# Prologue order of the query-bias load, its transpose and the first weight-bank copies on the scalar, tensor and vector engines

A Trainium2 kernel in raw Bass, reviewed for correctness before it was run.

## The reference

~~~python
import numpy as np
import jax
import jax.numpy as jnp
def _softmax(x, axis=-1):
    return jax.nn.softmax(x, axis=axis)
def _gelu(x):
    return jax.nn.gelu(x, approximate=True)
def _silu(x):
    return jax.nn.silu(x)
def _sigmoid(x):
    return jax.nn.sigmoid(x)
def _layernorm(x, axis=-1, eps=1e-05):
    m = jnp.mean(x, axis=axis, keepdims=True)
    v = jnp.var(x, axis=axis, keepdims=True)
    return (x - m) / jnp.sqrt(v + eps)
def _scatter_add(tgt, idx, src, axis=0):
    return tgt.at[idx].add(src)
def _segment_sum(src, seg, n):
    return jax.ops.segment_sum(src, seg, n)
kernel_name = 'mk_xattn_seq_d1_seqx_r8_e6c2ed'
def setup_inputs(seed: int=0):
    np.random.seed(seed)
    _w = jnp.asarray
    def _rec_inputs():
        import jax
        import jax.numpy as jnp
        _rk = jax.random.key(seed)
        x = -0.0002928 + 1 * jax.random.normal(jax.random.fold_in(_rk, 1), (16, 100, 128), jnp.float32)
        _lenS = 100 - jax.random.randint(jax.random.fold_in(_rk, 7), (16,), 0, max(1, 100 // 4) + 1, jnp.int32)
        _lenS2 = 1444 - jax.random.randint(jax.random.fold_in(_rk, 8), (16,), 0, max(1, 1444 // 4) + 1, jnp.int32)
        _ctx_1024P = jax.random.normal(jax.random.fold_in(_rk, 11), (16, 16, 128), jnp.float32)
        _ctx_1024c = jax.random.dirichlet(jax.random.fold_in(_rk, 511), 0.3 * jnp.ones((16,), jnp.float32), (16, 1444))
        _ctx_1024t = jnp.einsum('bsk,bkd->bsd', _ctx_1024c, _ctx_1024P)
        _ctx_1024t = _ctx_1024t * jax.lax.rsqrt(jnp.mean(jnp.square(_ctx_1024t)) + 1e-12) * 0.953939
        ctx_1024 = -1.39393e-06 + 0.999914 * (_ctx_1024t + 0.3 * jax.random.normal(jax.random.fold_in(_rk, 611), (16, 1444, 128), jnp.float32))
        return (x, ctx_1024)
    x, ctx_1024 = _rec_inputs()
    def _L0_xattn_setup():
        import jax, jax.numpy as jnp
        import numpy as np
        B, L, D_E = (2, 256, 128)
        H, D_Q = (16, 64)
        EPS = 1e-05
        key = jax.random.key(seed)
        ks = jax.random.split(key, 12)
        s_in = 1.0 / np.sqrt(D_E)
        s_mid = 1.0 / np.sqrt(H * D_Q)
        return {'pre_q': jax.random.normal(ks[0], (B, L, D_E), jnp.float32), 'pre_k': jax.random.normal(ks[1], (B, L, D_E), jnp.float32), 'Wq': jax.random.normal(ks[2], (D_E, H * D_Q), jnp.float32) * s_in, 'bq': jnp.zeros((H * D_Q,), jnp.float32), 'Wk': jax.random.normal(ks[3], (D_E, H * D_Q), jnp.float32) * s_in, 'bk': jnp.zeros((H * D_Q,), jnp.float32), 'Wv': jax.random.normal(ks[4], (D_E, H * D_Q), jnp.float32) * s_in, 'bv': jnp.zeros((H * D_Q,), jnp.float32), 'Wo': jax.random.normal(ks[5], (H * D_Q, D_E), jnp.float32) * s_mid, 'bo': jnp.zeros((D_E,), jnp.float32), 'gamma': jnp.ones((D_E,), jnp.float32), 'beta': jnp.zeros((D_E,), jnp.float32)}
    _L0_xattn_all = _L0_xattn_setup()
    _L0_xattn_in = {k: v for k, v in _L0_xattn_all.items() if k in ('Wq', 'bq', 'Wk', 'bk', 'Wv', 'bv', 'Wo', 'bo', 'gamma', 'beta')}
    del _L0_xattn_all
    return {'x': x, 'ctx_1024': ctx_1024, 'L0_xattn_Wq': _L0_xattn_in['Wq'], 'L0_xattn_bq': _L0_xattn_in['bq'], 'L0_xattn_Wk': _L0_xattn_in['Wk'], 'L0_xattn_bk': _L0_xattn_in['bk'], 'L0_xattn_Wv': _L0_xattn_in['Wv'], 'L0_xattn_bv': _L0_xattn_in['bv'], 'L0_xattn_Wo': _L0_xattn_in['Wo'], 'L0_xattn_bo': _L0_xattn_in['bo'], 'L0_xattn_gamma': _L0_xattn_in['gamma'], 'L0_xattn_beta': _L0_xattn_in['beta']}
def reference(x, ctx_1024, L0_xattn_Wq, L0_xattn_bq, L0_xattn_Wk, L0_xattn_bk, L0_xattn_Wv, L0_xattn_bv, L0_xattn_Wo, L0_xattn_bo, L0_xattn_gamma, L0_xattn_beta):
    import jax
    import jax.numpy as jnp
    def _L0_xattn_ref(pre_q, pre_k, Wq, bq, Wk, bk, Wv, bv, Wo, bo, gamma, beta):
        import jax, jax.numpy as jnp
        import numpy as np
        B, L, D_E = (2, 256, 128)
        H, D_Q = (16, 64)
        EPS = 1e-05
        b, ql, _ = pre_q.shape
        kl = pre_k.shape[1]
        q = (pre_q @ Wq + bq).reshape(b, ql, H, D_Q)
        k = (pre_k @ Wk + bk).reshape(b, kl, H, D_Q)
        v = (pre_k @ Wv + bv).reshape(b, kl, H, D_Q)
        scores = jnp.einsum('bqhd,bkhd->bhqk', q, k) / jnp.sqrt(jnp.float32(D_Q))
        attn = jax.nn.softmax(scores, axis=-1)
        ctx = jnp.einsum('bhqk,bkhd->bqhd', attn, v).reshape(b, ql, H * D_Q)
        out = ctx @ Wo + bo
        x = pre_q + out
        mu = jnp.mean(x, axis=-1, keepdims=True)
        var = jnp.mean(jnp.square(x - mu), axis=-1, keepdims=True)
        return (x - mu) * jax.lax.rsqrt(var + EPS) * gamma + beta
    x = _L0_xattn_ref(x, ctx_1024, L0_xattn_Wq, L0_xattn_bq, L0_xattn_Wk, L0_xattn_bk, L0_xattn_Wv, L0_xattn_bv, L0_xattn_Wo, L0_xattn_bo, L0_xattn_gamma, L0_xattn_beta)
    return x
_drawn_inputs = setup_inputs
def setup_inputs(seed=0):
    import zlib
    import numpy as np
    out = dict(_drawn_inputs(seed))
    spreads = {'L0_xattn_bq': (0.0, 0.417),
     'L0_xattn_bk': (0.0, 0.8),
     'L0_xattn_bv': (0.0, 0.1),
     'L0_xattn_bo': (0.0, 0.1),
     'L0_xattn_gamma': (1.0, 0.2),
     'L0_xattn_beta': (0.0, 0.1)}
    factors = {}
    for name, (base, spread) in spreads.items():
        noise = np.random.default_rng([zlib.crc32(name.encode()), seed]).standard_normal(out[name].shape)
        drawn = base * np.exp(spread * noise) if base else spread * noise
        out[name] = jnp.asarray(drawn.astype(out[name].dtype))
    for name, factor in factors.items():
        out[name] = (out[name] * factor).astype(out[name].dtype)
    return out
~~~

## The kernel before

This version passed the check below.

Parts that the change does not touch are left out, as marked.

~~~python
from contextlib import ExitStack
import concourse.bass as bass
from concourse import mybir
ALU = mybir.AluOpType
ACT = mybir.ActivationFunctionType
AX = mybir.AxisListType
F32 = mybir.dt.float32
F16 = mybir.dt.float16
BF16 = mybir.dt.bfloat16
P = 128
HEAD_DIM = 64
EPS = 1e-5
C_RANGE = 2.0 ** 5
C_SUM_RANGE = 2.0 ** 12
AX_RANGE = 2.0 ** 14
O_PART = 2.0 ** -5
P_RANGE = 2.0 ** 14
C_LEAST = 1e-30
NEVER = -1e30
def cross_attention_kernel(nc, x, ctx_in, Wq, bq, Wk, bk, Wv, bv, Wo, bo, gamma, beta, out):
    B, QL, D = x.shape
    KL = ctx_in.shape[1]
    H = Wq.shape[1] // HEAD_DIM
    D_H = H * HEAD_DIM
    PAIRS = H // 2
    ROWS = H * QL
    KT = -(-KL // P)
    KTAIL = KL - (KT - 1) * P
    assert 3 * KTAIL <= P and B % 2 == 0
    WHOLE, HALF = divmod(ROWS, P)
    assert HALF == P // 2 and WHOLE % 2 == 0
    IN_PAIR = 2 * WHOLE + 1
    MIXED = WHOLE
    UNITS = WHOLE + 1
    RESULTS = WHOLE // 2 + 1
    N = IN_PAIR * (B // 2)
    KEYW = 482
    LASTW = KL - 2 * KEYW
    SCOREW = 3 * KEYW
    LAG = 4
    FIRST_PARTS = 2
    PTS = 3
    FIRST_TILES = 9
    LOS = 3
    LOADS = 6
    TG = 4
    NT = KT // TG
    HG = 4
    NG = H // HG
    XG = 4
    NX = B // XG
    RING = 8
    P32S = 2
    UNSCALES = 4
    SCALE = float(HEAD_DIM) ** -0.5
    G_AT = 1
    G_AT_FIRST = 4
    LOAD_AT = 1
    STORE_AT = 2
    CHI_AT = (4, 6, 7)
    FIN_AT = 6
    SUM_AT = (5, 8)
    TOTAL_AT = 9
    SUMS = 2
    CT_HI_AT = 7
    CT_LO_AT = 8
    CT_LO_AT_FIRST = 9
    ROWS_AT = 9
    BACK_AT = 10
    TOP_AT = 11
# ... lines 71 to 112 left out
    with ExitStack() as es:
        def sb(name, shape, dt=F32):
            return es.enter_context(nc.sbuf_tensor(name, shape, dt))
        def sem(name):
            return es.enter_context(nc.semaphore(name))
# ... lines 118 to 126 left out
        c_raw = sb("c_raw", [P, 2, KT, D])
        ident = sb("ident", [P, P])
        ident_part = sb("ident_part", [P, 3, P], BF16)
        early_sb = sb("early_sb", [P, 4, PAIRS, P])
        w_t = [early_sb[:, i] for i in range(3)]
        bv_wide = early_sb[:, 3]
        a16 = early_sb[:, 0:2].rearrange("p i c e -> p (i c e)").bitcast(F16).rearrange(
            "p (h i d) -> p h i d", i=2, d=P)
        x16 = early_sb[:, 2:4].rearrange("p i c e -> p (i c e)").bitcast(F16)[:, 0:2 * B * QL].rearrange(
            "p (b i q) -> p b i q", i=2, q=QL)
        late_sb = sb("late_sb", [P, PAIRS, P])
        wo_sb = late_sb
        z, zn, zg, y = [late_sb[0:QL, 2 * i:2 * i + 2, :] for i in range(4)]
        bv_sb = sb("bv_sb", [P, PAIRS])
        ax_parts = sb("ax_parts", [P, 2, NG])
        ax_max = sb("ax_max", [P, 2], BF16)
# ... lines 143 to 175 left out
        p32 = sb("p32", [P, P32S, SCOREW])
        bq_rows = sb("bq_rows", [PAIRS, P])
        bq_pairs = sb("bq_pairs", [P, PAIRS, 2])
        nmax = sb("nmax", [P, RING])
        psums = sb("psums", [P, RING])
# ... lines 181 to 191 left out
        ps = es.enter_context(nc.psum_tensor("ps", [P, 8, 512], F32))
        O_BANK, JOB_BANK = 6, 7
# ... lines 194 to 198 left out
        s_c = [sem(f"context_loaded{i}") for i in range(2)]
        s_bq = sem("bq_loaded")
        s_bqt = sem("bq_turned")
        s_bqp = sem("bq_pairs_ready")
        s_bvl = sem("bv_loaded")
# ... lines 204 to 282 left out
        J_A, J_B, J_X = 4, 6, 8
        J_G = J_X + 1
        J_V0, J_V1, J_M0, J_M1, J_M2, J_M3, J_X1, J_X2, J_X3, J_R = range(J_G + NG, J_G + NG + 10)
        N_PRO = J_R + 1
        J_M = (J_M0, J_M1, J_M2, J_M3)
        A_JOBS = (J_A, J_A + 1, J_B, J_B + 1)
        BANKS = {J_X: 0, J_B: O_BANK, J_B + 1: JOB_BANK, J_G: 1, J_G + 1: 2, J_G + 2: 3, J_G + 3: 4,
                 J_V0: O_BANK, J_V1: O_BANK, J_M2: O_BANK, J_M3: O_BANK}
        BY_SCALAR = [1, 3, J_A, J_A + 1, J_B, J_B + 1, J_V1, J_M2]
        BY_VECTOR = [k for k in range(N_PRO) if k not in BY_SCALAR]
        ONCE = {0: (J_V0,), 1: (J_V1, J_M0), 2: (J_M1, J_M2), 3: (J_M3,), 8: (J_X1,), 9: (J_X2,), 10: (J_X3,), 17: (J_R,)}
        FIRST_TOP = 3
        X_SUM_AT = (9, 10)
        AX_TOTAL_AT = 11
        AX_AT = 12
        A16_AT = 13
        X16_AT = 18
        M_SUM_AT = (11, 12)
        M_TOTAL_AT = 17
        MTOP_AT = MIXED + TOP_AT
        M16_AT = MTOP_AT + 1
        RESIDUALS = 2
        WARM_UP = 12
        SUM_ORDER = [("a", 0, 0), ("a", 0, 1), ("context", 1, 0), ("context", 1, 1)]
# ... lines 307 to 315 left out
        def job_bank(k):
            return ps[:, BANKS.get(k, k if k < J_X else JOB_BANK), :]
        def every_other(g):
            first = g // 2 * 2 * HG + g % 2
# ... lines 320 to 415 left out
        def _(pe):
# ... lines 417 to 432 left out
                return mm
            def project_out_16(bank, heads):
                for h in heads:
                    rows = slice(QL * h, QL * (h + 1))
                    for i, j in ((0, 0), (1, 0), (0, 1)):
                        mm = pe.matmul(bank[:, 0:QL], m16[:, h, j, :], o16[:, i, rows], start=(h == 0 and i == j),
                                       stop=(h == H - 1 and j == 1))
                return mm
            def project_queries_16(bank, b, g):
                for c in range(HG):
                    for a_part, x_part in ((0, 0), (1, 0), (0, 1)):
                        mm = pe.matmul(bank[:, c * QL:(c + 1) * QL], a16[:, HG * g + c, a_part, :], x16[:, b, x_part, :],
                                       start=(a_part + x_part == 0), stop=(x_part == 1))
                return mm
            def project_out(bank, par, heads):
                for h in heads:
                    mm = pe.matmul(bank[0:QL, 0:P], o_t[:, par, h * QL:(h + 1) * QL], m_sb[:, h, :],
                                   start=(h == 0), stop=(h == H - 1), skip_group_check=True)
                return mm
            def transpose_weights(i, half, k):
                bank = take(k)
                pe.wait_ge(s_w[i][half], 16)
                for c in range(4):
                    col = (4 * half + c) * P
                    mm = pe.transpose(bank[:, c * P:(c + 1) * P], w_raw[i][:, col:col + P], ident[:, :])
                mm.then_inc(s_fill, 1)
            def transpose_x(g, k):
                bank = take(k)
                pe.wait_ge(s_x[0 if g == 0 else 1], 16)
                for c in range(XG):
                    mm = pe.transpose(bank[:, c * QL:(c + 1) * QL], x_sb[:, XG * g + c, :], ident[0:QL, 0:QL])
                return mm
            def head_products_by_two(lhs, rhs, g, k):
                even, odd = take(k), take(k + 1)
                for c in range(HG):
                    h = 2 * HG * (g // 2) + 2 * c
                    first = pe.matmul(even[:, c * P:(c + 1) * P], lhs[half_rows(h), h // 2, :],
                                      rhs[half_rows(h), h // 2, :], start=True, stop=True)
                    second = pe.matmul(odd[:, c * P:(c + 1) * P], lhs[half_rows(h + 1), h // 2, :],
                                       rhs[half_rows(h + 1), h // 2, :], start=True, stop=True)
                first.then_inc(s_fill, 1)
                second.then_inc(s_fill, 1)
            def head_products(lhs, rhs, g, k):
                bank = take(k)
                for c, h in enumerate(range(H)[every_other(g)]):
                    mm = pe.matmul(bank[:, c * P:(c + 1) * P], lhs[half_rows(h), h // 2, :],
                                   rhs[half_rows(h), h // 2, :], start=True, stop=True)
                mm.then_inc(s_fill, 1)
            def query_bias(bank):
                pe.wait_ge(s_bqp, 2)
                for c in range(PAIRS):
                    mm = pe.matmul(bank[:, XG * QL + 2 * c:XG * QL + 2 * c + 2], w_t[1][:, c, :], bq_pairs[:, c, :],
                                   start=True, stop=True)
                return mm
            def spread(column):
                return column.to_broadcast([P, P])
            def spread_context_max(bank, b):
                pe.wait_ge(s_cm, b + 1)
                pe.wait_ge(s_part_id, 2)
                pe.matmul(bank[:, 2 * P:3 * P], spread(c_top[:, :]), ident_part[:, min(b, 1), :], start=True, stop=True).then_inc(s_top, 1)
            def spread_ax_max(bank):
                pe.wait_ge(s_axc, 1)
                pe.wait_ge(s_part_id, 3)
                for i in range(2):
                    mm = pe.matmul(bank[:, i * P:(1 + i) * P], spread(ax_max[:, i:i + 1]), ident_part[:, 2, :], start=True, stop=True)
                mm.then_inc(s_axt, 1)
            pe.wait_ge(s_ident, 1)
            for _ in range(WARM_UP):
                pe.transpose(ps[:, JOB_BANK, 0:P], ident[:, :], ident[:, :])
            pe.wait_ge(s_bq, 16)
            pe.transpose(ps[:, JOB_BANK, 0:PAIRS], bq_rows[:, :], ident[0:PAIRS, 0:PAIRS]).then_inc(s_bqt, 1)
            for half in range(2):
                for i in range(2):
                    transpose_weights(i, half, 2 * half + i)
            for k in range(4):
                emptied(pe, k)
            head_products_by_two(w_t[0], w_t[1], 0, J_A)
            pe.wait_ge(s_bqp, 2)
            head_products_by_two(w_t[0], w_t[1], 2, J_B)
            query_bias(take(J_X))
            spread_context_max(job_bank(J_G + 2), 0)
            transpose_x(0, J_X).then_inc(s_fill, 1)
            for k in (J_A, J_A + 1, J_X):
                emptied(pe, k)
            for g in range(NG):
                if g == 2:
                    emptied(pe, J_B)
                    emptied(pe, J_B + 1)
                    pe.wait_ge(s_us, 1)
                project_queries(take(J_G + g), 0, g).then_inc(s_fill, 1)
            def bias_rows(k):
                bank = take(k)
                pe.wait_ge(s_small, 16 * 3)
                pe.wait_ge(s_const, 1)
                pe.wait_ge(s_bvw, 1)
                for c in range(PAIRS):
                    pe.matmul(bank[:, 0:P], bv_wide[:, c, :], wo_sb[:, c, :], start=(c == 0), stop=False)
                pe.matmul(bank[:, 0:P], ones_row[:, :], rows_sb[:, 0, :], start=False, stop=True)
                pe.matmul(bank[:, P:2 * P], ones_row[:, :], rows_sb[:, 1, :], start=True, stop=True)
                pe.matmul(bank[:, 2 * P:3 * P], ones_row[:, :], rows_sb[:, 2, :], start=True,
                          stop=True).then_inc(s_fill, 1)
            def once(k):
                if k in (J_V0, J_V1):
                    transpose_weights(2, 0 if k == J_V0 else 1, k)
                elif k in J_M:
                    emptied(pe, J_V0 if k in (J_M0, J_M1) else J_V1)
                    pe.wait_ge(s_wo, 16)
                    head_products(w_t[2], wo_sb, J_M.index(k), k)
                elif k == J_R:
                    bias_rows(k)
                else:
                    transpose_x(1 + (J_X1, J_X2, J_X3).index(k), k).then_inc(s_fill, 1)
            def scores(n):
                bank = 3 * (n % 2)
                for b, row, rows, at in segments(n):
                    if n == first_tile(b):
                        pe.wait_ge(s_cth[b % 2], 16 * (b // 2 + 1))
                    g = (row + rows - 1) // (HG * QL)
                    if b == 0 and g == 0:
                        pe.wait_ge(s_gf, 1)
                    elif row == 0 or g > (row - 1) // (HG * QL):
                        pe.wait_ge(s_gs, NG * b + g)
                if n > 1:
                    pe.wait_ge(s_exp, n - 1)
                else:
                    pe.wait_ge(s_never, n + 1)
                for part in range(3):
                    for k in range(3):
                        a, e = KEYW * k, min(KEYW * k + KEYW, KL)
                        for b, row, rows, at in segments(n):
                            if part == 2 and k == 0 and n == first_tile(b):
                                pe.wait_ge(s_ctl[b % 2], 16 * (b // 2 + 1))
                            g = (g_hi, g_lo, g_hi)[part][:, b % 2, row:row + rows]
                            ct = (ct_hi, ct_hi, ct_lo)[part][:, b % 2, a:e]
                            mm = pe.matmul(ps[at:at + rows, bank + k, 0:e - a], g, ct, start=(part == 0), stop=(part == 2))
                mm.then_inc(s_sc, 1)
            def weigh_hi(u, tiles, first):
                if first and u > 0:
                    pe.wait_ge(s_ot, results_before(u))
                for n in tiles_of(u):
                    pe.wait_ge(s_th[n % 2], halves(n))
                for b, row, rows, at in results_of(u):
                    if first and tiles_of(u)[0] == first_tile(b):
                        pe.wait_ge(s_chl, b + 1)
# ... lines 577 to 594 left out
            def weigh_part(u, b, rows, at, products, first, last):
                out_t = ps[:, O_BANK, at:at + rows]
                for i, (c, pt, t) in enumerate(products):
                    weights = c_tail[:, b % 2, :] if c is c_tail else c[:, b % 2, t, :]
# ... lines 599 to 614 left out
            def job(n):
                w, r = window(n)
                bank = ps[:, JOB_BANK, :]
                for k in ONCE.get(n, ()):
                    once(k)
# ... lines 620 to 660 left out
                if r == BACK_AT and w > 0 and in_parts(w - 1):
                    pe.wait_ge(s_of, w - FIRST_PARTS)
                    pe.transpose(bank[0:QL, P:2 * P], out_t[:, (w - 1) % 2, :], ident[:, :]).then_inc(s_bk, 1)
                if r == TOP_AT and w + 2 < B:
                    if w > 0:
# ... lines 666 to 677 left out
            def project_last(done, u):
                pe.wait_ge(s_ot, results_before(u))
                project_out(ps[:, JOB_BANK, :], (B - 1) % 2, range(done, heads_in(u)))
                return heads_in(u)
            for n in range(N + 2):
# ... lines 683 to 701 left out
            pe.wait_ge(s_ot, 2 * RESULTS * (B // 2))
            project_out(ps[:, JOB_BANK, :], (B - 1) % 2, range(done, H)).then_inc(s_fin, 1)
        def empty_prologue(eng, k, s_done, copy, scaled):
            eng.wait_ge(s_fill, k + 1)
# ... lines 706 to 708 left out
            elif k in A_JOBS:
                last = scaled(a_sb[:, every_other(A_JOBS.index(k)), :], split(bank, HG, P), SCALE)
            elif k == J_X:
                last = copy(xT[:, 0:XG, :], split(bank, XG, QL))
            elif k in (J_V0, J_V1):
                half = 0 if k == J_V0 else 4
                last = copy(w_t[2][:, half:half + 4, :], split(bank, 4, P))
            elif k == J_R:
                last = copy(rows_b[:, :, :], split(bank, 3, P))
            elif k in J_M:
                last = scaled(m_sb[:, every_other(J_M.index(k)), :], split(bank, HG, P), 1.0 / P_RANGE)
            else:
                g = 1 + (J_X1, J_X2, J_X3).index(k)
                last = copy(xT[:, XG * g:XG * g + XG, :], split(bank, XG, QL))
            last.then_inc(s_done, 1)
        def finish_rows(eng, b):
            par = b % 2
            eng.wait_ge(s_rd, b + 1)
            eng.tensor_scalar(zn[:, par, :], z[:, par, :], mv[:, par, 0:1], rstd[:, par:par + 1], ALU.subtract,
                              ALU.mult).then_inc(s_zn, 1)
            eng.wait_ge(s_zn, b + 1)
            eng.tensor_tensor(zg[:, par, :], zn[:, par, :], rows_b[0:QL, 1, :], ALU.mult).then_inc(s_zg, 1)
            eng.wait_ge(s_zg, b + 1)
            if b > 1:
                eng.wait_ge(s_out[par], 16 * (b // 2))
            eng.tensor_tensor(y[:, par, :], zg[:, par, :], rows_b[0:QL, 2, :], ALU.add).then_inc(s_y, 1)
        def query_columns(g):
            return slice(HG * QL * g, HG * QL * (g + 1))
        def query_group(g):
            return g_raw[:, HG * g:HG * g + HG, :].rearrange("p h q -> p (h q)")
        @block.vector
        def _(dve):
            scaled = lambda o, i, by: dve.tensor_scalar(o, i, by, None, ALU.mult)
            def empty(k):
                empty_prologue(dve, k, s_evd, dve.tensor_copy, scaled)
            dve.memset(bq_pairs[:, :, :], 0.0).then_inc(s_bqz, 1)
            dve.memset(mhalf[:, :], -0.5)
            dve.memset(c_max[:, NT:NT + 1], C_LEAST).then_inc(s_cleast, 1)
            dve.memset(p_lo[:, :, KL + 2 * KTAIL:KT * P], 0.0)
            dve.memset(ax_parts[:, :, :], 0.0).then_inc(s_axz, 1)
            dve.memset(ones_row[:, :], 1.0).then_inc(s_const, 1)
            def context_max(g):
                dve.wait_ge(s_cf[g], 16 if g < NT - 1 else 16 * (LOADS - NT + 1))
                dve.tensor_reduce(c_max[:, g:g + 1], c_raw[:, 0, TG * g:TG * g + TG, :].rearrange("p t d -> p (t d)"),
                                  AX.X, ALU.max, apply_absolute_value=True).then_inc(s_am, 1)
                if g == NT - 1:
                    dve.wait_ge(s_cleast, 1)
                    dve.wait_ge(s_am, NT)
                    dve.tensor_reduce(c_top[:, :], c_max[:, 0:NT + 1], AX.X, ALU.max).then_inc(s_cm, 1)
            def context_total(b):
                dve.wait_ge(s_sum, summed("context", b, SUMS - 1))
                dve.wait_ge(s_top, b)
                dve.tensor_reduce(c_top[:, :], c_max[:, NT - SUMS:NT + 1], AX.X, ALU.add).then_inc(s_cm, 1)
            def context_scale(b, bank):
                dve.wait_ge(s_top, b + 1)
                if b > 1:
                    dve.wait_ge(s_chl, b - 1)
                if b >= UNSCALES:
                    dve.wait_ge(s_z, b - UNSCALES + 1)
                    dve.wait_ge(s_ot, RESULTS * (b - UNSCALES + 1))
                un = unscale[:, b % UNSCALES:b % UNSCALES + 1]
                dve.tensor_reduce(un, bank[:, 2 * P:3 * P], AX.X, ALU.max).then_inc(s_us, 1)
                dve.wait_ge(s_us, b + 1)
                dve.reciprocal(alpha[:, b % 2:b % 2 + 1], un).then_inc(s_al, 1)
            def first_queries(g, bank):
                heads = slice(HG * g, HG * g + HG)
                return dve.scalar_tensor_tensor(
                    out=g_raw[:, heads, :], in0=split(bank, HG, QL), scalar=unscale[:, 0:1],
                    in1=gb_b[:, 0, heads].unsqueeze(2).to_broadcast([P, HG, QL]), op0=ALU.mult, op1=ALU.add)
            dve.wait_ge(s_bqt, 1)
            dve.wait_ge(s_bqz, 1)
            for i in range(2):
                rows = slice(HEAD_DIM * i, HEAD_DIM * i + HEAD_DIM)
                dve.tensor_copy(bq_pairs[rows, :, i], ps[rows, JOB_BANK, 0:PAIRS]).then_inc(s_bqp, 1)
            empty(0)
            empty(2)
            for g in range(NT):
                context_max(g)
            context_scale(0, job_bank(J_G + 2))
            empty(J_X)
            dve.tensor_scalar(gb_sb[:, :], job_bank(J_X)[:, XG * QL:XG * QL + H], SCALE, None, ALU.mult).then_inc(s_gb, 1)
            for g in range(NT):
                tiles = slice(TG * g, TG * g + TG)
                dve.wait_ge(s_chi, g + 1)
                dve.scalar_tensor_tensor(out=c_lo[:, 0, tiles, :].rearrange("p t d -> p (t d)"),
                                         in0=c_raw[:, 0, tiles, :].rearrange("p t d -> p (t d)"), scalar=alpha[:, 0:1],
                                         in1=c_hi[:, 0, tiles, :].rearrange("p t d -> p (t d)"),
                                         op0=ALU.mult, op1=ALU.subtract).then_inc(s_clf, 1)
            dve.wait_ge(s_gsc, 1)
            for g in range(NG):
                dve.wait_ge(s_fill, J_G + g + 1)
                first_queries(g, job_bank(J_G + g)).then_inc(s_evd, 1)
                if g == 1:
                    dve.memset(ps[:, 2, LASTW:KEYW], NEVER).then_inc(s_never, 1)
                    dve.wait_ge(s_part, 1)
                    dve.tensor_tensor(g_lo[:, 0, query_columns(0)], query_group(0), g_hi[:, 0, query_columns(0)],
                                      ALU.subtract).then_inc(s_gf, 1)
            emptied(dve, J_A + 1)
            dve.memset(ps[:, 5, LASTW:KEYW], NEVER).then_inc(s_never, 1)
            def parts_scale():
                dve.wait_ge(s_axt, 1)
                dve.tensor_reduce(ax_top[:, :], split(ps[:, JOB_BANK, :], 2, P), AX.X, ALU.max).then_inc(s_axa, 1)
                dve.wait_ge(s_axa, 1)
                dve.tensor_scalar(ax_un[:, :], ax_top[:, :], C_LEAST, 1.0 / AX_RANGE, ALU.max, ALU.mult).then_inc(s_axu, 1)
                dve.wait_ge(s_axu, 1)
                dve.tensor_tensor(g_un[:, :], ax_un[:, 0:1], ax_un[:, 1:2], ALU.mult).then_inc(s_axs, 1)
                dve.reciprocal(ax_scale[:, :], ax_un[:, :]).then_inc(s_axs, 1)
            def m_parts_scale():
                dve.wait_ge(s_mt, 1)
                dve.tensor_reduce(m_top[:, :], ps[:, JOB_BANK, 3 * P:4 * P], AX.X, ALU.max).then_inc(s_ma, 1)
                dve.wait_ge(s_ma, 1)
                dve.tensor_scalar(m_un[:, :], m_top[:, :], C_LEAST, 1.0 / AX_RANGE, ALU.max, ALU.mult).then_inc(s_mu, 1)
                dve.wait_ge(s_mu, 1)
                dve.reciprocal(m_scale[:, :], m_un[:, :]).then_inc(s_ms, 1)
            def row_max(n):
                bank = 3 * (n % 2)
                dve.wait_ge(s_sc, n + 1)
                dve.tensor_reduce(nmax[:, n % RING:n % RING + 1], ps[:, bank:bank + 3, 0:KEYW], AX.XY, ALU.max,
                                  negate=True).then_inc(s_nm, 1)
            def row_inverse(n):
                i = n % RING
                dve.wait_ge(s_exp, n + 1)
                dve.tensor_scalar(rsum[:, i:i + 1], psums[:, i:i + 1], 1.0 / P_RANGE, None, ALU.mult).then_inc(s_rs, 1)
                dve.wait_ge(s_rs, n + 1)
                dve.reciprocal(rinv[:, i:i + 1], rsum[:, i:i + 1]).then_inc(s_ri, 1)
            def lo_part(n):
                par, i = n % 2, n % RING
                dve.wait_ge(s_hi, n + 1)
                if n >= LOS:
                    dve.wait_ge(s_tl[n % LOS], turns(n - LOS))
                dve.scalar_tensor_tensor(out=p_lo[:, n % LOS, 0:KL], in0=p32[:, n % P32S, 0:KL], scalar=rinv[:, i:i + 1],
                                         in1=p_hi[:, par, 0:KL], op0=ALU.mult, op1=ALU.subtract).then_inc(s_lo, 1)
            def take_rows(b):
                par = b % 2
                if in_parts(b):
                    dve.wait_ge(s_bk, b - FIRST_PARTS + 1)
                    at = P
                else:
                    dve.wait_ge(s_fin, b + 1)
                    at = 0
                dve.wait_ge(s_xres, b // RESIDUALS + 1)
                if b > 1:
                    dve.wait_ge(s_y, b - 1)
                dve.tensor_tensor(z[:, par, :], ps[0:QL, JOB_BANK, at:at + D], x_sb[:, b, :], ALU.add).then_inc(s_z, 1)
                dve.wait_ge(s_z, b + 1)
                dve.bn_stats(stats[:, par, :], z[:, par, :]).then_inc(s_st, 1)
                dve.wait_ge(s_st, b + 1)
                dve.bn_aggr(mv[:, par, :], stats[:, par, :]).then_inc(s_ag, 1)
            for n in range(N + 1):
                if n < N:
                    row_max(n)
                if n < LAG:
                    for k in ONCE.get(n, ()):
                        if k in BY_VECTOR:
                            empty(k)
                if n == FIRST_TOP - 2:
                    context_total(1)
                if n >= 1:
                    lo_part(n - 1)
                if n == N:
                    break
                w, r = window(n)
                if r == TOTAL_AT and w + 2 < B:
                    context_total(w + 2)
                if n == AX_TOTAL_AT:
                    dve.wait_ge(s_sum, summed("x", 0, 1))
                    dve.tensor_reduce(ax_max[:, :], ax_parts[:, :, :], AX.X, ALU.add).then_inc(s_axc, 1)
                if n == M_TOTAL_AT:
                    dve.wait_ge(s_sum, summed("m", 0, 1))
                    dve.tensor_reduce(m_max[:, :], m_parts[:, :], AX.X, ALU.add).then_inc(s_mc, 1)
                row_inverse(n)
                if w > 0 and r == (BACK_AT if in_parts(w - 1) else ROWS_AT):
                    take_rows(w - 1)
                if n >= LAG:
                    for k in ONCE.get(n, ()):
                        if k in BY_VECTOR:
                            empty(k)
                if n == FIRST_TOP:
                    context_scale(1, ps[:, JOB_BANK, :])
                if r == TOP_AT and w + 2 < B:
                    context_scale(w + 2, ps[:, JOB_BANK, :])
                if n == AX_AT:
                    parts_scale()
                if n == MTOP_AT:
                    m_parts_scale()
            take_rows(B - 1)
            finish_rows(dve, B - 1)
        @block.scalar
        def _(act):
            act.dma_start(bq_rows[:, :], bq.rearrange("(c p) -> c p", p=P)).then_inc(s_bq, 16)
            for half in range(2):
                cols = slice(half * D_H // 2, (half + 1) * D_H // 2)
                act.dma_start(w_raw[1][:, cols], Wk[:, cols]).then_inc(s_w[1][half], 16)
            act.wait_ge(s_ident, 1)
            act.activation(table[:, :], ident[:, 0:1], ACT.Exp)
            scaled = lambda o, i, by: act.mul(o, i, by)
            def empty(k):
                empty_prologue(act, k, s_eva, act.copy, scaled)
            def context_hi(b, g):
                if g == 0:
                    act.wait_ge(s_al, b + 1)
                    if b > 1:
                        act.wait_ge(s_pv, RESULTS * (b - 1))
                tiles = slice(TG * g, TG * g + TG)
                act.activation(c_hi[:, b % 2, tiles, :], c_raw[:, b % 2, tiles, :], ACT.Copy,
                               scale=alpha[:, b % 2:b % 2 + 1]).then_inc(s_chi, 1)
            def magnitudes(place, rows, data, total):
                if place > 1:
                    act.wait_ge(s_sum, place - 1)
                act.activation(unused[0:rows, 0:data.shape[1]], data, ACT.Abs, accum_out=total).then_inc(s_sum, 1)
            def context_sum(b, i):
                if i == 0:
                    act.wait_ge(s_c[b % 2], context_landed(b))
                    act.wait_ge(s_cm, b)
                tiles = slice(KT // SUMS * i, KT // SUMS * (i + 1))
                magnitudes(summed("context", b, i), P, c_raw[:, b % 2, tiles, :].rearrange("p t d -> p (t d)"),
                           c_max[:, NT - SUMS + i:NT - SUMS + i + 1])
            def a_sum(i):
                act.wait_ge(s_axz, 1)
                for k in A_JOBS[2 * i:2 * i + 2]:
                    emptied(act, k)
                magnitudes(summed("a", 0, i), P, a_sb[:, H // 2 * i:H // 2 * (i + 1), :].rearrange("p h d -> p (h d)"),
                           ax_parts[:, 0, i:i + 1])
            for k in (1, 3, J_A, J_A + 1, J_B, J_B + 1):
                empty(k)
            a_sum(0)
            for g in range(NT):
                context_hi(0, g)
            for g in range(NG):
                emptied(act, J_G + g)
                act.copy(g_hi[:, 0, query_columns(g)], query_group(g)).then_inc(s_part, 1)
                if g == 0:
                    a_sum(1)
            def x_sum(i):
                act.wait_ge(s_x[1], 16)
                act.wait_ge(s_axz, 1)
                magnitudes(summed("x", 0, i), QL, x_sb[:, B // 2 * i:B // 2 * (i + 1), :].rearrange("p b d -> p (b d)"),
                           ax_parts[0:QL, 1, i:i + 1])
            def m_sum(i):
                for k in J_M:
                    emptied(act, k)
                magnitudes(summed("m", 0, i), P, m_sb[:, H // 2 * i:H // 2 * (i + 1), :].rearrange("p h e -> p (h e)"),
                           m_parts[:, i:i + 1])
            def exponentials(n):
                i, bank = n % RING, 3 * (n % 2)
                act.wait_ge(s_nm, n + 1)
                if n >= P32S:
                    act.wait_ge(s_lo, n - P32S + 1)
                    act.wait_ge(s_pt, n - P32S + 1)
                act.activation(p32[:, n % P32S, :].rearrange("p (k w) -> p k w", w=KEYW), ps[:, bank:bank + 3, 0:KEYW],
                               ACT.Exp, bias=nmax[:, i:i + 1], accum_out=psums[:, i:i + 1]).then_inc(s_exp, 1)
            def hi_part(n):
                par, i = n % 2, n % RING
                act.wait_ge(s_ri, n + 1)
                if n > 1:
                    act.wait_ge(s_th[par], halves(n - 2))
                act.activation(p_hi[:, par, 0:KL], p32[:, n % P32S, 0:KL], ACT.Copy, scale=rinv[:, i:i + 1]).then_inc(s_hi, 1)
            def hi_tail(n):
                par, i = n % 2, n % RING
                if n >= LOS:
                    act.wait_ge(s_tl[n % LOS], turns(n - LOS))
                tail = p32[:, n % P32S, (KT - 1) * P:KL].unsqueeze(1).to_broadcast([P, 2, KTAIL])
                act.activation(p_lo[:, n % LOS, KL:KL + 2 * KTAIL].rearrange("p (i k) -> p i k", i=2), tail, ACT.Copy,
                               scale=rinv[:, i:i + 1]).then_inc(s_pt, 1)
            def take_queries(b, g):
# ... lines 974 to 976 left out
                act.wait_ge(s_gs, NG * (b - 1) + g)
                act.activation(g_raw[:, HG * g:HG * g + HG, :], split(ps[:, JOB_BANK, :], HG, QL), ACT.Copy,
                               scale=by).then_inc(s_gv, 1)
            def columns_out(b):
                act.wait_ge(s_fin, b + 1)
                act.wait_ge(s_fu, b - FIRST_PARTS + 1)
                act.activation(out_t[:, b % 2, :], ps[:, JOB_BANK, 0:QL], ACT.Copy,
                               scale=fin_un[:, b % 2:b % 2 + 1]).then_inc(s_of, 1)
            def take_result(u):
                for i, (b, row, rows, at) in enumerate(results_of(u)):
                    act.wait_ge(s_pv, results_before(u) + len(results_of(u)))
                    if row == 0 and b > 1:
                        act.wait_ge(s_fin, b - 1)
                    act.activation(o_t[:, b % 2, row:row + rows], ps[:, O_BANK, at:at + rows], ACT.Copy,
                                   scale=O_PART if in_parts(b) else unscale[:, b % UNSCALES:b % UNSCALES + 1]).then_inc(s_ot, 1)
            def take_results(n):
# ... lines 993 to 998 left out
            for n in range(N + LAG):
                if n >= LAG:
                    take_results(n)
                else:
                    for k in ONCE.get(n, ()):
                        if k in BY_SCALAR:
                            empty(k)
                if n < N:
                    exponentials(n)
# ... lines 1008 to 1025 left out
                if n >= LAG:
                    for k in ONCE.get(n, ()):
                        if k in BY_SCALAR:
                            empty(k)
                if A16_AT <= n < A16_AT + NG:
                    g = n - A16_AT
# ... lines 1032 to 1049 left out
        def _(pool):
            pool.memset(ident[:, :], 0.0).then_inc(s_id0, 1)
            pool.wait_ge(s_id0, 1)
            pool.affine_select(out=ident[:, :], in_=ident[:, :], compare_op=ALU.not_equal, fill=1.0, base=0,
                               pattern=[[-1, P]], channel_multiplier=1).then_inc(s_ident, 1)
            pool.memset(c_raw[:, :, KT - 1, :], 0.0).then_inc(s_zero, 1)
            pool.wait_ge(s_ident, 1)
            for i, top in enumerate((C_RANGE, C_SUM_RANGE, 1.0)):
                pool.tensor_scalar(ident_part[:, i, :], ident[:, :], 1.0 / top, 1.0, ALU.mult, ALU.mult).then_inc(s_part_id, 1)
            pool.dma_start(bv_sb[:, :], bv.rearrange("(c p) -> p c", p=P), allow_slow_non_contiguous=True).then_inc(s_bvl, 16)
            for i, r in enumerate((bo, gamma, beta)):
# ... lines 1061 to 1149 left out
            pool.tensor_copy(bv_wide[:, :, :],
                             bv_sb[:, :].unsqueeze(2).to_broadcast([P, PAIRS, P])).then_inc(s_bvw, 1)
            def residual(i):
                if i == 0:
# ... lines 1154 to 1195 left out
_INS = ['x', 'ctx_1024', 'L0_xattn_Wq', 'L0_xattn_bq', 'L0_xattn_Wk', 'L0_xattn_bk', 'L0_xattn_Wv', 'L0_xattn_bv',
        'L0_xattn_Wo', 'L0_xattn_bo', 'L0_xattn_gamma', 'L0_xattn_beta']
_OUTS = [((16, 100, 128), 'float32')]
def kernel(**inputs):
# ... lines 1200 to 1205 left out
    for name in _INS:
        a = _np.ascontiguousarray(inputs[name])
        arrays[f"in_{name}_dram"] = a
        args.append(nc.dram_tensor(f"in_{name}_dram", a.shape, _mybir.dt.from_np(a.dtype), kind="ExternalInput").ap())
    for i, (shape, dtype) in enumerate(_OUTS):
        dt = _mybir.dt.from_np(_np.dtype(dtype))
        args.append(nc.dram_tensor(f"out_{i}_dram", shape, dt, kind="ExternalOutput").ap())
# ... lines 1213 to 1217 left out
~~~

## The change

The query bias is small and is needed only for the bias columns of job `J_X` in bank 0, so it should not stand in front of the weights. The change issues the `bq` load behind the two halves of `Wk` on the scalar queue and turns the bias on the tensor engine after the four weight transposes. The vector engine copies weight banks 0 and 2 out before it waits for the turned bias. The first head products should then start sooner while the arithmetic stays the same.

~~~diff
--- before.py
+++ after.py
@@ -498,13 +498,13 @@
                 mm.then_inc(s_axt, 1)
             pe.wait_ge(s_ident, 1)
             for _ in range(WARM_UP):
                 pe.transpose(ps[:, JOB_BANK, 0:P], ident[:, :], ident[:, :])
-            pe.wait_ge(s_bq, 16)
-            pe.transpose(ps[:, JOB_BANK, 0:PAIRS], bq_rows[:, :], ident[0:PAIRS, 0:PAIRS]).then_inc(s_bqt, 1)
             for half in range(2):
                 for i in range(2):
                     transpose_weights(i, half, 2 * half + i)
+            pe.wait_ge(s_bq, 16)
+            pe.transpose(ps[:, JOB_BANK, 0:PAIRS], bq_rows[:, :], ident[0:PAIRS, 0:PAIRS]).then_inc(s_bqt, 1)
             for k in range(4):
                 emptied(pe, k)
             head_products_by_two(w_t[0], w_t[1], 0, J_A)
             pe.wait_ge(s_bqp, 2)
@@ -774,8 +774,10 @@
                 heads = slice(HG * g, HG * g + HG)
                 return dve.scalar_tensor_tensor(
                     out=g_raw[:, heads, :], in0=split(bank, HG, QL), scalar=unscale[:, 0:1],
                     in1=gb_b[:, 0, heads].unsqueeze(2).to_broadcast([P, HG, QL]), op0=ALU.mult, op1=ALU.add)
+            empty(0)
+            empty(2)
             dve.wait_ge(s_bqt, 1)
             dve.wait_ge(s_bqz, 1)
             for i in range(2):
                 rows = slice(HEAD_DIM * i, HEAD_DIM * i + HEAD_DIM)
@@ -894,12 +896,12 @@
             take_rows(B - 1)
             finish_rows(dve, B - 1)
         @block.scalar
         def _(act):
-            act.dma_start(bq_rows[:, :], bq.rearrange("(c p) -> c p", p=P)).then_inc(s_bq, 16)
             for half in range(2):
                 cols = slice(half * D_H // 2, (half + 1) * D_H // 2)
                 act.dma_start(w_raw[1][:, cols], Wk[:, cols]).then_inc(s_w[1][half], 16)
+            act.dma_start(bq_rows[:, :], bq.rearrange("(c p) -> c p", p=P)).then_inc(s_bq, 16)
             act.wait_ge(s_ident, 1)
             act.activation(table[:, :], ident[:, 0:1], ACT.Exp)
             scaled = lambda o, i, by: act.mul(o, i, by)
             def empty(k):
~~~

## The check

The check is the build for the chip, then a run in the instruction-level simulator with its race detector on. The run must end, and the outputs must be finite and agree with the reference within bounds. The ways it can end:

A. it passes
B. a data race: two accesses to the same memory (SBUF, PSUM or DRAM) that nothing orders, a PSUM bank conflict among them
C. a semaphore race: a wait that different increments can meet, or an increment or clear that is not ordered with a wait and can change what the wait sees
D. deadlock or hang: instructions wait on each other for ever, whether the build finds the cycle, the simulator stops, or the run times out
E. NaN or inf turns up in an output or on the way
F. wrong values: finite, but they differ from the reference by more than the check allows
G. a read of memory that was never written or still holds another tile's data, or an access out of bounds
H. the build refuses the kernel: no space, an operand or instruction that the hardware rules do not allow, or a check of the builder such as low-precision accumulation
I. the chip stops the program with an error

## The review, before the run

**Least trusted place: the vector prologue.** The hunk at line 774 adds `empty(0)` and `empty(2)` before `dve.wait_ge(s_bqt, 1)`. It removes nothing. The old pair stands after the `bq_pairs` copies and before `for g in range(NT): context_max(g)`, outside the hunk. The next hunk, `-894 +896`, keeps the offset of two lines, so the old pair is still there. The vector engine therefore runs jobs 0, 2, bias copies, 0, 2.

**Data written twice.** Jobs 0 and 2 are the halves of `Wq` (`transpose_weights(i, half, 2 * half + i)` with i = 0), so each `empty` writes half of `w_t[0]`. The second pair waits only for `s_fill >= 1` and `s_fill >= 3`, both long met.

The tensor engine passes `for k in range(4): emptied(pe, k)`. Jobs 0 and 2 are the first two of `BY_VECTOR`, so that needs `s_evd` = 2, which the first pair already gives. `head_products_by_two(w_t[0], w_t[1], 0, J_A)` then reads `w_t[0]` chunks 0 to 3, exactly what the second `empty(0)` writes.

- Tensor to vector, the last edge before this is `s_bqt`, signalled before the products.
- Vector to tensor, `pe.wait_ge(s_bqp, 2)` comes after the J_A products, and `s_bqp` is raised before the second pair.
- Nothing orders the read with the write. That the bytes are equal does not remove the race.
- The J_B products read chunks 4 to 7 against the second `empty(2)` in the same way.

**Bank 0.** `BANKS` gives J_X bank 0. `query_bias(take(J_X))` writes columns 400 to 415 there, after `s_bqp >= 2`. The second `empty(0)` still reads bank 0, and nothing holds the tensor engine back, because `emptied(0)` was satisfied by the first copy. The Trainium skill's PSUM page says that two engines in one bank and quadrant at once raise a collision rather than stall. A late copy would also pick up bias columns as weights.

**Counts on `s_evd`.** Every later wait is met two increments early. J_X is third in `BY_VECTOR`, so `emptied(J_X)` wants 3. The second `empty(0)` supplies it before the vector engine has copied `xT` out of bank 0. `project_queries` for batch 0 can then start before its queries are in SBUF. This comes after the `w_t[0]` conflict. The extra increments cannot hang anything, since all the visible waits are `wait_ge`. One engine raises `s_evd` in program order, so this is a wrong count and not competing increments.

**Moved tensor work.** The bias transpose still writes `ps[:, JOB_BANK, 0:PAIRS]` after the warm-up on the same engine. J_B + 1 takes that bank only after `s_bqp >= 2`, when both vector reads are done. Safe.

**Deadlock.** The first `empty(0)` and `empty(2)` need `s_fill` 1 and 3. The tensor engine reaches those without the bias, needing only `s_w` and `s_ident`. It then waits for `s_bq`, which the scalar queue issues without waiting for anybody. No cycle.

**Scalar queue.** The `bq` load moves behind two `Wk` loads, each with its own semaphore. `s_bq` still gets one 16, and its wait is on the tensor engine before the read of `bq_rows`. Safe.

**`bq_pairs`.** The memset is followed by `s_bqz` and its wait, and the two copies fill disjoint partition halves. Unchanged.

**Shapes, space, numerics.** There are no new operands, buffers or dtypes. With a single pair of copies the arithmetic would be the same as before.

**Which shows first.** The unordered read and write of `w_t[0]` come at the very first head products, before the early read of `xT` can matter. A race report is the likely first failure. An uninitialised read or wrong values would follow only if that went unreported.

Chances: A 4%, B 85%, C 3%, D 1%, E 1%, F 2%, G 3%, H 0.5%, I 0.5%.

Forecast: B.

## The result

The version failed with a data race.

~~~text
RaceCondition: Single-core race (core 0)
WRITE(early_sb) without proper synchronization with prior op WRITE(early_sb) which is DVE instruction #7, but this WRITE is only synchronized with DVE instructions through #1.
Prior Instruction I-10153 : DVE TensorCopy wait:S[prologue_bank_filled]>=1 out=[dt.float32@early_sb_set:[[4096, 128], [1, 512]]] in=[dt.float32@ps_set:[[4096, 128], [1, 512]]]  update:S[prologue_bank_emptied_by_vector]++1
Current Instruction I-10161 : DVE TensorCopy wait:S[prologue_bank_filled]>=1 out=[dt.float32@early_sb_set:[[4096, 128], [1, 512]]] in=[dt.float32@ps_set:[[4096, 128], [1, 512]]]  update:S[prologue_bank_emptied_by_vector]++1
~~~

## The repair

A later version passed the same check. Against the failing version:

~~~diff
--- before.py
+++ after.py
@@ -776,20 +776,18 @@
                     out=g_raw[:, heads, :], in0=split(bank, HG, QL), scalar=unscale[:, 0:1],
                     in1=gb_b[:, 0, heads].unsqueeze(2).to_broadcast([P, HG, QL]), op0=ALU.mult, op1=ALU.add)
             empty(0)
             empty(2)
             dve.wait_ge(s_bqt, 1)
             dve.wait_ge(s_bqz, 1)
             for i in range(2):
                 rows = slice(HEAD_DIM * i, HEAD_DIM * i + HEAD_DIM)
                 dve.tensor_copy(bq_pairs[rows, :, i], ps[rows, JOB_BANK, 0:PAIRS]).then_inc(s_bqp, 1)
-            empty(0)
-            empty(2)
             for g in range(NT):
                 context_max(g)
             context_scale(0, job_bank(J_G + 2))
             empty(J_X)
             dve.tensor_scalar(gb_sb[:, :], job_bank(J_X)[:, XG * QL:XG * QL + H], SCALE, None, ALU.mult).then_inc(s_gb, 1)
             for g in range(NT):
                 tiles = slice(TG * g, TG * g + TG)
                 dve.wait_ge(s_chi, g + 1)
                 dve.scalar_tensor_tensor(out=c_lo[:, 0, tiles, :].rearrange("p t d -> p (t d)"),
~~~

## Why

**The fault.** The change adds `empty(0)` and `empty(2)` ahead of `dve.wait_ge(s_bqt, 1)` and leaves the old pair standing after the `bq_pairs` copies. The vector engine therefore copies weight banks 0 and 2 into `early_sb` twice.

**The message.** Both instructions named are a DVE TensorCopy from `ps` to `early_sb`. They wait for the same count, `prologue_bank_filled >= 1`, and raise the same semaphore, `prologue_bank_emptied_by_vector`. In `empty_prologue` the wait is `eng.wait_ge(s_fill, k + 1)`, so a count of 1 means k = 0 on both sides. They are the first and the second `empty(0)`.

The numbers agree with the vector block. Its first six instructions are memsets: `bq_pairs`, `mhalf`, `c_max`, `p_lo`, `ax_parts` and `ones_row`. Counting from 1 and leaving out the waits, the first `empty(0)` is #7. Next come the first `empty(2)` as #8, the two `bq_pairs` copies as #9 and #10, and the second `empty(0)` as #11.

**Why only "through #1".** Between #7 and #11 the vector engine waits on three semaphores.

- `s_fill` is raised by the tensor engine. The waits are for 3 in the first `empty(2)` and 1 in the second `empty(0)`.
- `s_bqt` is raised by the bias transpose. On the tensor engine that transpose stands before `for k in range(4): emptied(pe, k)`, the first shown place after the weight transposes where that engine waits for the vector copies. So it brings back no news of #7.
- `s_bqz` is raised by the first memset, which is #1.

No vector wait in that stretch is on the semaphore that #7 raises. The checker did not accept program order on the vector engine as order between these two writes of the same bytes. This does not extend to every engine: the `WARM_UP` transposes on the tensor engine write the same bytes of `JOB_BANK` with no wait between them, in versions that passed. Equal bytes did not excuse the pair.

**What else the duplicate does (not run).** The second `empty(0)` writes part of `w_t[0]` while the J_A head products may read it. It reads bank 0 while `query_bias` may write there. It also raises the emptied count once more, and the second `empty(2)` raises it again, so waits for later vector jobs could pass two increments early. The message itself shows the extra increment. The bodies of `take` and `emptied` are left out, so the exact counts they wait for are inferred from the order of `BY_VECTOR`. The run stopped at the write against the write and settles none of this.

**The repair.** It deletes the second `empty(0)` and `empty(2)` and nothing else. That version passed, so those two lines are the whole fault in this check. It is a cure: the second writes are gone, the count is raised once per job again, and no extra copy reads a bank that has been handed on. A vector wait on the emptied count before the second pair would answer this message only, leaving the extra increments and the conflict with the tensor engine (not run).

**What has nothing to do with it.** The later `bq` load on the scalar queue, the later bias transpose on the tensor engine and the earlier first pair of copies all remain in the version that passed.

**Not settled.** Neither run shows whether the checker would have named the tensor engine next, or what values the failing version would have produced.

## On a chip

The reported pair alone would probably do no harm, since both copies write the same values if bank 0 still holds the weights; the Trainium skill's VectorE page measures same-engine read-after-write without a semaphore as unsafe but gives no such measurement for two writes. The duplicate as a whole could do harm: its second read of bank 0 can meet the bias matmuls there, which by the skill's PSUM page raises a collision error and can return wrong data, and by the counts inferred above its extra increments can release `xT` before it is written. Whether the timing brings either about is not shown.

## The review in hindsight

The forecast was right, and the deciding step was checking the diff for a removal: "It removes nothing. The old pair stands after the `bq_pairs` copies". The offset of two lines in the next hunk confirmed it.

The review named a different pair from the one the tool reported first. Under "Data written twice" it turned to the tensor engine's read of `w_t[0]`, and under "Which shows first" it wrote "The unordered read and write of `w_t[0]` come at the very first head products". It never asked whether the two writes were ordered with each other, and so took program order on the vector engine for granted.

The code showed otherwise. The vector block already guards one write after another on the same engine: the memset of `bq_pairs` raises `s_bqz`, and `dve.wait_ge(s_bqz, 1)` stands before the copies into it. The review noted that wait as unchanged without carrying the rule over to `w_t[0]`. Listing the vector waits between the two `empty(0)` calls would have shown none on the emptied count.

## What to carry to other kernels

When a change moves a block of instructions, check that the diff deletes the old place as well as adding the new one; here two lines left behind were the whole fault. For each repeated instruction, test its write against its own earlier write, even when both are on the vector engine: here the race detector wanted a semaphore between them, and equal bytes did not help. Then count the extra increments on every semaphore the repeated instruction raises.
